# A change to a kernel

A Trainium2 kernel in raw Bass. Each change is traced through the code before it is run; then its result is given, and at the end why.

## The inputs

From the reference program:

~~~python
kernel_name = 'mk_lm_tower_d1_tok_ids768_r4_7f8bb7'
~~~

The reference program's inputs, by name, type and shape:

~~~text
x: int32 [4, 1024]
L0_tok_W: float32 [8000, 192]
L0_attn_ln_w: float32 [192]
L0_attn_ln_b: float32 [192]
L0_attn_in_proj_w: float32 [768, 192]
L0_attn_conv_w: float32 [384, 1, 4]
L0_attn_conv_b: float32 [384]
L0_attn_x_proj_w: float32 [80, 384]
L0_attn_dt_proj_w: float32 [384, 48]
L0_attn_dt_proj_b: float32 [384]
L0_attn_A_log: float32 [384, 16]
L0_attn_D_param: float32 [384]
L0_attn_out_proj_w: float32 [192, 384]
L0_ffn_ln_gamma: float32 [192]
L0_ffn_ln_beta: float32 [192]
L0_ffn_router_w: float32 [192, 8]
L0_ffn_w1: float32 [8, 192, 768]
L0_ffn_w2: float32 [8, 768, 192]
~~~

## The kernel

This version passes the check below. Parts that the changes do not touch are left out, as marked.

~~~python
from contextlib import ExitStack
import numpy as np
import concourse.bass as bass
from concourse import mybir
F32 = mybir.dt.float32
BF16 = mybir.dt.bfloat16
U32 = mybir.dt.uint32
I32 = mybir.dt.int32
ALU = mybir.AluOpType
ACT = mybir.ActivationFunctionType
AX_X = mybir.AxisListType.X
P = 128
VOCAB = 8000
D = 192
DH = D - P
DI = 384
MT = DI // P
N = 16
TAPS = 4
R = 48
BATCH, SEQ = 4, 1024
TOK = BATCH * SEQ
CH = 512
TPC = CH // P
HALVES = SEQ // CH
NCH = TOK // CH
GT = TOK // P
DFF, E = 768, 8
FT = DFF // P
EPS = 1e-5
DT0, B0, C0, XR = 0, 64, 96, 112
CG = 2
ROW_ID, ROW_W, ROW_E, ROW = D, D + 1, D + 3, D + 5
TS = 256
TT = TS // P
LIST = TOK + TS
PAD_ROW = E * LIST
NT = 40
assert (2 * TOK + E * (TS - 1)) // TS < NT and NT % 4 == 0
HALO = TAPS - 1
HS = 4
AHEAD = 3
PAST = 0x7FFFFFFF
EXP_LN = "natural_log_exp_and_others"
ORDER = ["pre TA", "pre TB", "post OUT0", "pre IN0", "post OUT1", "pre IN1", "pre IN2", "pre CONV0",
         "post TA", "post TB", "pre CONV1", "pre CONV2", "post LOGITS", "pre RES0", "pre XP", "pre RES1",
         "pre RES2", "pre DT0", "pre DT1", "pre DT2", "post RANKS"]
USES = len(ORDER)
PRE = [x[4:] for x in ORDER if x.startswith("pre ")]
POST = [x[5:] for x in ORDER if x.startswith("post ")]
def bank_of(b, i):
    return i % 2, b * USES + i // 2
def pre_use(b, r, what):
    if isinstance(b, int) and 2 * b + r < 2:
        return bank_of(0, (2 * b + r) * len(PRE) + PRE.index(what))
    return bank_of(b, 2 * len(PRE) + (r - 2) * USES + ORDER.index("pre " + what))
def post_use(b, r, what):
    if isinstance(b, int) and 2 * b + r >= NCH - 2:
        return bank_of(0, 2 * len(PRE) + (NCH - 2) * USES + (2 * b + r - NCH + 2) * len(POST) + POST.index(what))
    return bank_of(b, 2 * len(PRE) + r * USES + ORDER.index("post " + what))
def settle(eng, passed):
    eng.sem_inc(passed, 1)
def mamba_moe(nc, ids, emb, c128, ident_d, sel_d, before_d, w_in, w_x, w_dt, w_out, router_w, w1, w2,
              out, c_scratch, lists):
    with ExitStack() as ctx:
        def sb(name, shape, dt=F32, stack=ctx):
            return stack.enter_context(nc.sbuf_tensor(name, shape, dt))
        def ps(name, shape, stack=ctx):
            return stack.enter_context(nc.psum_tensor(name, shape, F32))
        def sem(name):
            return ctx.enter_context(nc.semaphore(name))
# ... lines 72 to 86 left out
        pre_norm, post_norm = Norm("pre"), Norm("post")
# ... lines 88 to 107 left out
        at = 11
# ... lines 109 to 125 left out
        def layer_norm_power(pool, w, k):
            pool.wait_ge(w.var_ready, k + 1)
            nc.gpsimd.tensor_tensor(w.rstd[:, :], w.var_eps[:, :], minus_half[:, :], ALU.pow)\
                .then_inc(w.rstd_done, 1)
# ... lines 130 to 136 left out
        with ExitStack() as mctx:
# ... lines 138 to 157 left out
            sp_one = sb("sp_one", [P, MT, CH], F32, mctx)
            delta = sb("delta", [P, 2, MT, CH], F32, mctx)
            du = sb("du", [P, 2, MT, CH], F32, mctx)
# ... lines 161 to 166 left out
            before = sb("before", [P, P], F32, mctx)
# ... lines 168 to 205 left out
            silu_done = sem("silu_done")
            rows_ready = sem("rows_ready")
            split_step = sem("split_step")
            parts_ready = sem("parts_ready")
            c_stored = sem("c_stored")
            c_loaded = [sem(f"c_loaded{k}") for k in range(2)]
            nabs_done = sem("nabs_done")
            exp_done = sem("exp_done")
            one_done = sem("one_done")
            ln_done = sem("ln_done")
            sp_step = sem("sp_step")
            delta_ready = sem("delta_ready")
            du_ready = sem("du_ready")
            b_bc_ready = sem("b_bc_ready")
            dbu_ready = sem("dbu_ready")
# ... lines 221 to 240 left out
            def no(b, r):
                return b * 2 + r
# ... lines 243 to 291 left out
            def _(pool):
# ... lines 293 to 305 left out
                for g in range(GT):
                    if g in (0, TPC):
                        pool.wait_ge(h_zero, 1 if g == 0 else 2)
                    nc.gpsimd.indirect_dma_start(
                        h_all[:, g, :], None, emb, bass.IndirectOffsetOnAxis(ids_sb[:, g:g + 1].bitcast(U32), 0),
                        bounds_check=VOCAB - 1, oob_is_err=False).then_inc(gathered[min(g // TPC, 2)], 16)
                pool.wait_ge(half_ready, 1)
                for k in range(4):
                    layer_norm_power(pool, pre_norm, k)
# ... lines 315 to 319 left out
                def scan_chunk(b, r, first=False, last=False):
                    c, s = no(b, r), r % 2
                    for n in range(N):
                        q = c * N + n
                        if n == 0 and not first:
                            pool.wait_ge(slots_ready, c)
                        if n % CG == 0:
                            g = n // CG
                            pool.wait_ge(c_loaded[g % 2], 16 * (N // CG // 2 * c + g // 2 + 1))
                            settle(pool, passed)
                        pool.wait_ge(scanned, MT * (q + 1) + 2)
                        if s == 0:
                            settle(pool, passed)
                            nc.gpsimd.tensor_copy(h_last[:, :, n:n + 1], hst[:, n % 2, :, CH - 1:CH])\
                                .then_inc(last_saved, 1)
                        pool.wait_ge(hc_added, q + 1)
                        nc.gpsimd.tensor_tensor(hc[:, n % HS, :, :], hst[:, n % 2, :, :],
                                                c_bc[:, (n // CG) % 2, n % CG:n % CG + 1, :].broadcast_to([P, MT, CH]),
                                                ALU.mult).then_inc(hc_ready, 1)
                        if not last and n in (5, 8):
                            layer_norm_power(pool, pre_norm, 2 * (c + 2) + (n == 8))
                        if not first and n in (3, 4):
                            layer_norm_power(pool, post_norm, 2 * (c - 1) + (n == 4))
                        if not first and 6 <= n < 14:
                            scatter(b, r - 2, n - 6)
                scan_chunk(0, 0, first=True)
                with pool.Fori(0, BATCH - 1) as b:
                    scan_chunk(b, 1)
                    scan_chunk(b, 2)
                scan_chunk(BATCH - 1, 1, last=True)
                pool.wait_ge(slots_ready, NCH)
                for k in range(2 * TPC):
                    scatter(BATCH - 1, 0, k)
                for step in range(2):
                    layer_norm_power(pool, post_norm, 2 * (NCH - 1) + step)
                pool.wait_ge(slots_ready, NCH + 1)
                for k in range(2 * TPC):
                    scatter(BATCH - 1, 1, k)
                pool.wait_ge(scattered[0], 16 * 2 * TPC * BATCH)
                pool.wait_ge(scattered[1], 16 * 2 * TPC * (BATCH + 1))
            @block.scalar
            def _(act):
                act.wait_ge(weights_in, 16 * 11)
                nc.scalar.preload_act_table_set(EXP_LN)
                nc.scalar.activation(a_exp[:, :, :], a_log, ACT.Exp).then_inc(a_exp_done, 1)
                act.wait_ge(a_exp_done, 1)
                nc.scalar.mul(a_neg[:, :, :], a_exp[:, :, :], -1.0).then_inc(a_ready, 1)
                act.wait_ge(a_ready, 1)
                def evacuate(b, r, u, dst, r0=0, r1=P, **kw):
                    k, uses = pre_use(b, r, u)
                    act.wait_ge(filled[k], uses + 1)
                    func = ACT.Identity if kw else ACT.Copy
                    nc.scalar.activation(dst, work[k][r0:r1, :], func, **kw).then_inc(freed[k], 1)
# ... lines 373 to 381 left out
                def norm_out(b, r):
                    evacuate(b, r, "TA", xn_a[:, :], scale=ln_w[0], bias=ln_b[0])
                    evacuate(b, r, "TB", xn_b[:, :], 0, DH, scale=ln_w[1], bias=ln_b[1])
                def xin_out(b, r, m):
                    if m == 0:
                        act.wait_ge(halo_ready, no(b, r) + 1)
                    evacuate(b, r, f"IN{m}", xin[:, m, HALO:HALO + CH])
                def gres_out(b, r, m):
                    evacuate(b, r, f"RES{m}", gres[:, r % 2, m, :])
                def conv_out(b, r, m):
                    evacuate(b, r, f"CONV{m}", u_sb[:, r % 2, m, :], bias=conv_b[:, m, :])
                def silus(b, r, gate_chunk):
                    k, uses = pre_use(b, r, "CONV2")
                    act.wait_ge(freed[k], uses + 2)
                    nc.scalar.activation(u_sb[:, r % 2, :, :], u_sb[:, r % 2, :, :], ACT.Silu).then_inc(silu_done, 1)
                    if gate_chunk:
                        nc.scalar.activation(gres[:, 1 - r % 2, :, :], gres[:, 1 - r % 2, :, :], ACT.Silu)\
                            .then_inc(silu_done, 1)
                    nc.scalar.preload_act_table_set(EXP_LN)
                def rows_out(b, r):
                    c = no(b, r)
                    k, uses = pre_use(b, r, "XP")
                    act.wait_ge(filled[k], uses + 1)
                    nc.scalar.activation(b_rows[:, :], work[k][B0:B0 + N, :], ACT.Copy).then_inc(rows_ready, 1)
                    if not (isinstance(c, int) and c == 0):
                        act.wait_ge(c_stored, 16 * c)
                    nc.scalar.activation(c_rows[:, :], work[k][C0:C0 + N, :], ACT.Copy).then_inc(rows_ready, 1)
                    evacuate(b, r, "XP", dt_sb[:, :], DT0, DT0 + R)
                def dt_out(b, r):
                    for m in range(MT):
                        evacuate(b, r, f"DT{m}", delta[:, r % 2, m, :], bias=dt_b[:, m, :])
                def softplus_exp(b, r):
                    act.wait_ge(nabs_done, no(b, r) + 1)
                    nc.scalar.activation(du[:, r % 2, :, :], du[:, r % 2, :, :], ACT.Exp).then_inc(exp_done, 1)
                def softplus_ln(b, r):
                    act.wait_ge(sp_step, 2 * no(b, r) + 1)
                    nc.scalar.activation(sp_one[:, :, :], sp_one[:, :, :], ACT.Ln).then_inc(ln_done, 1)
                def scan_chunk(b, r, first=False, last=False):
                    c, s = no(b, r), r % 2
                    act.wait_ge(delta_ready, c + 1)
                    for n in range(N):
                        for m in range(MT):
                            i = (c * N + n) * MT + m
                            act.wait_ge(scanned, i + 1)
                            nc.scalar.activation(decay[:, (n * MT + m) % 2, :], delta[:, s, m, :], ACT.Exp,
                                                 scale=a_neg[:, m, n:n + 1]).then_inc(decay_ready, 1)
                        if last and n == 3:
                            nc.scalar.activation(gres[:, s, :, :], gres[:, s, :, :], ACT.Silu).then_inc(silu_done, 1)
                            nc.scalar.preload_act_table_set(EXP_LN)
                        if not first and n == 8:
                            post_norm_out(b, r - 1)
                        if not first and n == 11:
                            router_exp(b, r - 1)
                        if last:
                            continue
                        if n == 3:
                            norm_out(b, r + 1)
                        if n in (4, 5, 6):
                            xin_out(b, r + 1, n - 4)
                        if n in (7, 8, 9):
                            conv_out(b, r + 1, n - 7)
                        if n == 9:
                            silus(b, r + 1, True)
                        if n == 10:
                            gres_out(b, r + 1, 0)
                        if n == 11:
                            rows_out(b, r + 1)
                            gres_out(b, r + 1, 1)
                        if n == 12:
                            gres_out(b, r + 1, 2)
                        if n == 13:
                            dt_out(b, r + 1)
                        if n == 14:
                            softplus_exp(b, r + 1)
                        if n == 15:
                            softplus_ln(b, r + 1)
                norm_out(0, 0)
                for m in range(MT):
                    xin_out(0, 0, m)
                for m in range(MT):
                    conv_out(0, 0, m)
                silus(0, 0, False)
                gres_out(0, 0, 0)
                rows_out(0, 0)
                gres_out(0, 0, 1)
                gres_out(0, 0, 2)
                dt_out(0, 0)
                softplus_exp(0, 0)
                softplus_ln(0, 0)
                scan_chunk(0, 0, first=True)
                with act.Fori(0, BATCH - 1) as b:
                    scan_chunk(b, 1)
                    scan_chunk(b, 2)
                scan_chunk(BATCH - 1, 1, last=True)
                post_norm_out(BATCH - 1, 1)
                router_exp(BATCH - 1, 1)
            @block.tensor
            def _(pe):
                pe.wait_ge(weights_in, 16 * 11)
                pe.wait_ge(diag_ready, 1)
                def claim(use):
                    k, uses = use
                    pe.wait_ge(freed[k], uses + 1)
                    return k
                def moved(b, r, u):
                    k, uses = pre_use(b, r, u)
                    pe.wait_ge(freed[k], uses + 2)
                def turn(b, r):
                    pe.wait_ge(pre_norm.norm_done, 2 * no(b, r) + 2)
                    for u, c0, rows in (("TA", 0, P), ("TB", P, DH)):
                        k = claim(pre_use(b, r, u))
                        settle(pe, passed)
                        for i in range(TPC):
                            mm = nc.tensor.transpose(work[k][0:rows, i * P:(i + 1) * P],
                                                     x1[:, i, c0:c0 + rows], ident[:, :])
                        mm.then_inc(filled[k], 1)
                def project_in(b, r, u, m):
                    if u == "IN0":
                        moved(b, r, "TA")
                        moved(b, r, "TB")
                    k = claim(pre_use(b, r, u))
                    nc.tensor.matmul(work[k][:, :], w_in_a[:, m * P:(m + 1) * P], xn_a[:, :], start=True, stop=False)
                    nc.tensor.matmul(work[k][:, :], w_in_b[:, m * P:(m + 1) * P], xn_b[:, :], start=False, stop=True)\
                        .then_inc(filled[k], 1)
                def convolve(b, r, m):
                    moved(b, r, f"IN{m}")
                    k = claim(pre_use(b, r, f"CONV{m}"))
                    for tap in range(TAPS):
                        mm = nc.tensor.matmul(work[k][:, :], conv_diag[:, m, tap, :], xin[:, m, tap:tap + CH],
                                              start=(tap == 0), stop=(tap == TAPS - 1))
                    mm.then_inc(filled[k], 1)
                def project_x(b, r):
                    c = no(b, r)
                    pe.wait_ge(silu_done, 2 * c + 1)
                    k = claim(pre_use(b, r, "XP"))
                    for m in range(MT):
                        mm = nc.tensor.matmul(work[k][0:XR, :], w_x_sb[:, m, :], u_sb[:, r % 2, m, :],
                                              start=(m == 0), stop=(m == MT - 1))
                    mm.then_inc(filled[k], 1)
                def project_dt(b, r):
                    moved(b, r, "XP")
                    for m in range(MT):
                        k = claim(pre_use(b, r, f"DT{m}"))
                        nc.tensor.matmul(work[k][:, :], w_dt_sb[:, m * P:(m + 1) * P], dt_sb[:, :],
                                         start=True, stop=True).then_inc(filled[k], 1)
                def post_turn(b, r):
                    pe.wait_ge(post_norm.norm_done, 2 * no(b, r) + 2)
                    for what, c0, rows in (("TA", 0, P), ("TB", P, DH)):
                        k = claim(post_use(b, r, what))
                        settle(pe, passed)
                        for i in range(TPC):
                            mm = nc.tensor.transpose(work[k][0:rows, i * P:(i + 1) * P],
                                                     row[:, r % 2, i, c0:c0 + rows], ident[:, :])
                        mm.then_inc(filled[k], 1)
                def route(b, r):
                    for what in ("TA", "TB"):
                        k, uses = post_use(b, r, what)
                        pe.wait_ge(freed[k], uses + 2)
                    k = claim(post_use(b, r, "LOGITS"))
                    for i in range(TPC):
                        for part, (xm, rt) in enumerate(((xm_a, router_a), (xm_b, router_b))):
                            mm = nc.tensor.matmul(work[k][:, i * E:(i + 1) * E], xm[:, i * P:(i + 1) * P], rt[:, :],
                                                  start=(part == 0), stop=(part == 1))
                    mm.then_inc(filled[k], 1)
                def rank(b, r):
                    pe.wait_ge(picked, no(b, r) + 1)
                    k = claim(post_use(b, r, "RANKS"))
                    both = pick[:, 2, :, :].rearrange("p i e -> p (i e)")
                    nc.tensor.matmul(work[k][:, 0:TPC * E], before[:, :], both, start=True, stop=True)
                    nc.tensor.matmul(work[k][:, TPC * E:2 * TPC * E], ones[:, :], both, start=True, stop=True)\
                        .then_inc(filled[k], 1)
                def project_out(b, r, pair):
                    pe.wait_ge(gated, no(b, r) + 1)
                    k = claim(post_use(b, r, f"OUT{pair}"))
                    for i in range(2):
                        t = (2 * pair + i) * P
                        for m in range(MT):
                            mm = nc.tensor.matmul(work[k][:, i * D:(i + 1) * D], yg[:, m, t:t + P],
                                                  w_out_sb[:, m, :], start=(m == 0), stop=(m == MT - 1))
                    mm.then_inc(filled[k], 1)
                def broadcast_b(b, r, n):
                    if n >= N:
                        r, n = r + 1, n - N
                    c = no(b, r)
                    if n == 0:
                        pe.wait_ge(parts_ready, c + 1)
                    pe.wait_ge(dbu_ready, c * N + n + 1)
                    nc.tensor.matmul(b_bc[:, :], sel[:, n, :], b_parts[:, r % 2, :], start=True, stop=True)\
                        .then_inc(b_bc_ready, 1)
                def skip(b, r):
                    c = no(b, r)
                    if not (isinstance(c, int) and c == 0):
                        pe.wait_ge(gated, c)
                    for m in range(MT):
                        nc.tensor.matmul(y_ps[:, m, :], d_diag[:, m, :], u_sb[:, r % 2, m, :], start=True, stop=False)
                def scan_chunk(b, r, first=False, last=False):
                    c = no(b, r)
                    if first:
                        for n in range(AHEAD):
                            broadcast_b(b, r, n)
                    for n in range(N):
                        if n == 0:
                            broadcast_b(b, r, AHEAD)
                            skip(b, r)
                        pe.wait_ge(hc_ready, c * N + n + 3)
                        for m in range(MT):
                            mm = nc.tensor.matmul(y_ps[:, m, :], ident[:, :], hc[:, n % HS, m, :],
                                                  start=False, stop=(n == N - 1))
                        mm.then_inc(hc_added, 1)
                        if n > 0 and not (last and n + AHEAD >= N):
                            broadcast_b(b, r, n + AHEAD)
                        if not last and n == 0:
                            turn(b, r + 1)
                        if not first and n in (1, 2):
                            project_out(b, r - 1, n - 1)
                        if not last and n in (1, 2, 3):
                            project_in(b, r + 1, f"IN{n - 1}", n - 1)
                        if not last and n == 4:
                            convolve(b, r + 1, 0)
                        if not first and n == 5:
                            post_turn(b, r - 1)
                        if not last and n in (5, 6):
                            convolve(b, r + 1, n - 4)
                        if not first and n == 7:
                            route(b, r - 1)
                        if not last and n == 7:
                            project_in(b, r + 1, "RES0", MT)
                        if not last and n == 8:
                            project_x(b, r + 1)
                            project_in(b, r + 1, "RES1", MT + 1)
                        if not last and n == 9:
                            project_in(b, r + 1, "RES2", MT + 2)
                        if not last and n == 10:
                            project_dt(b, r + 1)
                        if not first and n == 11:
                            rank(b, r - 1)
                turn(0, 0)
                for m in range(MT):
                    project_in(0, 0, f"IN{m}", m)
                for m in range(MT):
                    convolve(0, 0, m)
                project_in(0, 0, "RES0", MT)
                project_x(0, 0)
                project_in(0, 0, "RES1", MT + 1)
                project_in(0, 0, "RES2", MT + 2)
                project_dt(0, 0)
                scan_chunk(0, 0, first=True)
                with pe.Fori(0, BATCH - 1) as b:
                    scan_chunk(b, 1)
                    scan_chunk(b, 2)
                scan_chunk(BATCH - 1, 1, last=True)
                for pair in range(TPC // 2):
                    project_out(BATCH - 1, 1, pair)
# ... lines 635 to 638 left out
            def _(dve):
# ... lines 640 to 646 left out
                dve.wait_ge(start_ready, 1)
                nc.vector.memset(b_parts[:, :, :], 0.0)
                nc.vector.memset(xin[:, :, 0:HALO], 0.0).then_inc(halo_ready, 1)
                for reads in (scanned, last_saved, hc_ready):
                    nc.vector.sem_inc(reads, 2)
                nc.vector.sem_inc(hc_added, HS)
                for reads in (*freed, dbu_ready):
                    nc.vector.sem_inc(reads, 1)
                dve.wait_ge(weights_in, 16 * 11)
                for m in range(MT):
                    for tap in range(TAPS):
                        nc.vector.tensor_scalar(conv_diag[:, m, tap, :], ident[:, :], conv_w[:, m, tap:tap + 1],
                                                None, ALU.mult)
                    last_diag = nc.vector.tensor_scalar(d_diag[:, m, :], ident[:, :], d_par[:, m, :], None, ALU.mult)
                last_diag.then_inc(diag_ready, 1)
                x1_tiles = [x1[:, i, :] for i in range(TPC)]
                def norm_source(b, r):
                    return [h_all[:, bass.ds((no(b, r)) * TPC + i, 1), :].rearrange("p a d -> p (a d)")
                            if not isinstance(b, int) else h_all[:, no(b, r) * TPC + i, :] for i in range(TPC)]
                def norm_stats(b, r, step):
                    layer_norm_stats(dve, pre_norm, norm_source(b, r) if step == 0 else x1_tiles, 2 * no(b, r) + step)
                def norm_apply(b, r, step):
                    if step == 0 and not (isinstance(b, int) and no(b, r) == 0):
                        pb, pr = (b, r - 1)
                        k, uses = pre_use(pb, pr, "TB")
                        dve.wait_ge(filled[k], uses + 1)
                    layer_norm_apply(dve, pre_norm, norm_source(b, r) if step == 0 else x1_tiles, x1_tiles,
                                     2 * no(b, r) + step)
                def next_halo(b, r):
                    k, uses = pre_use(b, r - 1, "CONV2")
                    dve.wait_ge(filled[k], uses + 1)
                    settle(dve, passed)
                    if r % 2:
                        nc.vector.tensor_copy(xin[:, :, 0:HALO], xin[:, :, CH:CH + HALO]).then_inc(halo_ready, 1)
                    else:
                        nc.vector.memset(xin[:, :, 0:HALO], 0.0).then_inc(halo_ready, 1)
                def split_b(b, r):
                    c, s = no(b, r), r % 2
                    dve.wait_ge(rows_ready, 2 * c + 1)
                    nc.vector.tensor_copy(b_part[:, 0, :], b_rows[:, :])
                    nc.vector.tensor_copy(b_parts[0:N, s, :], b_rows[:, :]).then_inc(split_step, 1)
                    dve.wait_ge(split_step, 4 * c + 1)
                    nc.vector.tensor_tensor(b_rows[:, :], b_rows[:, :], b_part[:, 0, :], ALU.subtract)\
                        .then_inc(split_step, 1)
                    dve.wait_ge(split_step, 4 * c + 2)
                    nc.vector.tensor_copy(b_part[:, 1, :], b_rows[:, :])
                    nc.vector.tensor_copy(b_parts[32:32 + N, s, :], b_rows[:, :]).then_inc(split_step, 1)
                    dve.wait_ge(split_step, 4 * c + 3)
                    nc.vector.tensor_tensor(b_rows[:, :], b_rows[:, :], b_part[:, 1, :], ALU.subtract)\
                        .then_inc(split_step, 1)
                    dve.wait_ge(split_step, 4 * c + 4)
                    nc.vector.tensor_copy(b_parts[64:64 + N, s, :], b_rows[:, :]).then_inc(parts_ready, 1)
                def softplus_abs(b, r):
                    c, s = no(b, r), r % 2
                    for m in range(MT):
                        k, uses = pre_use(b, r, f"DT{m}")
                        dve.wait_ge(freed[k], uses + 2)
                    nc.vector.scalar_tensor_tensor(du[:, s, :, :], delta[:, s, :, :], -1.0, delta[:, s, :, :],
                                                   ALU.mult, ALU.min).then_inc(nabs_done, 1)
                def softplus_mid(b, r):
                    c, s = no(b, r), r % 2
                    dve.wait_ge(exp_done, c + 1)
                    nc.vector.tensor_scalar(sp_one[:, :, :], du[:, s, :, :], 1.0, None, ALU.add).then_inc(one_done, 1)
                    dve.wait_ge(one_done, c + 1)
                    nc.vector.scalar_tensor_tensor(du[:, s, :, :], sp_one[:, :, :], 1.0, du[:, s, :, :],
                                                   ALU.subtract, ALU.subtract).then_inc(sp_step, 1)
                    dve.wait_ge(sp_step, 2 * c + 1)
                    nc.vector.scalar_tensor_tensor(delta[:, s, :, :], delta[:, s, :, :], 0.0, du[:, s, :, :],
                                                   ALU.max, ALU.subtract).then_inc(sp_step, 1)
                def softplus_end(b, r):
                    c, s = no(b, r), r % 2
                    dve.wait_ge(ln_done, c + 1)
                    dve.wait_ge(sp_step, 2 * c + 2)
                    nc.vector.tensor_tensor(delta[:, s, :, :], delta[:, s, :, :], sp_one[:, :, :], ALU.add)\
                        .then_inc(delta_ready, 1)
                    dve.wait_ge(delta_ready, c + 1)
                    dve.wait_ge(silu_done, 2 * c + 1)
                    nc.vector.tensor_tensor(du[:, s, :, :], delta[:, s, :, :], u_sb[:, s, :, :], ALU.mult)\
                        .then_inc(du_ready, 1)
                def post_norm_source(b, r):
                    if isinstance(b, int):
                        return [h_all[:, no(b, r) * TPC + i, :] for i in range(TPC)]
                    return [h_all[:, bass.ds(no(b, r) * TPC + i, 1), :].rearrange("p a d -> p (a d)")
                            for i in range(TPC)]
                def post_norm_first(b, r):
                    for pair in range(TPC // 2):
                        k, uses = post_use(b, r, f"OUT{pair}")
                        dve.wait_ge(freed[k], uses + 2)
                    settle(dve, passed)
                    layer_norm_stats(dve, post_norm, post_norm_source(b, r), 2 * no(b, r))
                def post_norm_mid(b, r):
                    c = no(b, r)
                    x3_tiles = [x3[:, i, :] for i in range(TPC)]
                    layer_norm_apply(dve, post_norm, post_norm_source(b, r), x3_tiles, 2 * c)
                    h = h_all[:, bass.ds(c * TPC, TPC), :]
                    nc.vector.tensor_tensor(h, h, x3[:, :, :], ALU.add).then_inc(residual_added, 1)
                    layer_norm_stats(dve, post_norm, x3_tiles, 2 * c + 1)
                def post_norm_last(b, r):
                    c, s = no(b, r), r % 2
                    if not (isinstance(c, int) and c == 0):
                        dve.wait_ge(scattered[s], 16 * 2 * TPC * (b + (r + 1) // 2))
                    layer_norm_apply(dve, post_norm, [x3[:, i, :] for i in range(TPC)],
                                     [row[:, s, i, 0:D] for i in range(TPC)], 2 * c + 1)
                def router_max(b, r):
                    c = no(b, r)
                    k, uses = post_use(b, r, "LOGITS")
                    dve.wait_ge(filled[k], uses + 1)
                    logits = work[k][:, 0:TPC * E].rearrange("p (i e) -> p i e", e=E)
                    nc.vector.tensor_reduce(col[:, 0, :], logits, AX_X, ALU.max).then_inc(soft_step, 1)
                    dve.wait_ge(soft_step, 2 * c + 1)
                    nc.vector.tensor_tensor(prob[:, 0, :, :], logits,
                                            col[:, 0, :].unsqueeze(2).broadcast_to([P, TPC, E]),
                                            ALU.subtract).then_inc(soft_step, 1)
                    dve.wait_ge(soft_step, 2 * c + 2)
                    settle(dve, freed[k])
# ... lines 762 to 829 left out
                def add_out(b, r, pair):
                    k, uses = post_use(b, r, f"OUT{pair}")
                    dve.wait_ge(filled[k], uses + 1)
                    h = h_all[:, bass.ds(no(b, r) * TPC + 2 * pair, 2), :]
                    nc.vector.tensor_tensor(h, h, work[k][:, 0:2 * D].rearrange("p (a d) -> p a d", a=2),
                                            ALU.add).then_inc(freed[k], 1)
                def scan_chunk(b, r, first=False, last=False):
                    c, s = no(b, r), r % 2
# ... lines 838 to 840 left out
                    for n in range(N):
# ... lines 842 to 844 left out
                        nc.vector.tensor_tensor(
                            dbu[:, n % 2, :, :], du[:, s, :, :],
                            b_bc[:, :].rearrange("p (a t) -> p a t", a=1).broadcast_to([P, MT, CH]),
                            ALU.mult).then_inc(dbu_ready, 1)
                        dve.wait_ge(dbu_ready, q + 2)
                        dve.wait_ge(hc_ready, q + 1)
                        if s == 0:
# ... lines 852 to 854 left out
                            init = 0.0 if s == 0 else h_last[:, m, n:n + 1]
                            nc.vector.tensor_tensor_scan(hst[:, n % 2, m, :], decay[:, (n * MT + m) % 2, :],
                                                         dbu[:, n % 2, m, :], init, ALU.mult, ALU.add)\
                                .then_inc(scanned, 1)
                        if not first and n == 1:
                            gate(b, r - 1)
                        if not first and n in (3, 4):
                            add_out(b, r - 1, n - 3)
                        if not first:
                            if n == 4:
                                post_norm_first(b, r - 1)
                            if n == 5:
                                post_norm_mid(b, r - 1)
                            if n == 6:
                                post_norm_last(b, r - 1)
                            if n == 9:
                                router_max(b, r - 1)
                            if n == 12:
                                choose(b, r - 1)
                            if n == 14:
                                find_slots(b, r - 1)
                        if last:
                            continue
                        if n == 5:
                            norm_stats(b, r + 2, 0)
                        if n == 7:
                            norm_apply(b, r + 2, 0)
                            norm_stats(b, r + 2, 1)
                        if n == 10:
                            norm_apply(b, r + 2, 1)
                        if n == 10:
                            next_halo(b, r + 2)
                        if n == 12:
                            split_b(b, r + 1)
                        if n == 13:
                            softplus_abs(b, r + 1)
                        if n == 14:
                            softplus_mid(b, r + 1)
                    if not last:
                        softplus_end(b, r + 1)
                for k in range(2):
                    dve.wait_ge(gathered[k], 16 * TPC)
                    for step in range(2):
                        norm_stats(0, k, step)
                        norm_apply(0, k, step)
                    if k == 0:
                        dve.wait_ge(weights_in, 16 * 11)
                next_halo(0, 1)
                split_b(0, 0)
                softplus_abs(0, 0)
                softplus_mid(0, 0)
                softplus_end(0, 0)
                dve.wait_ge(gathered[2], 16 * (GT - 2 * TPC))
                scan_chunk(0, 0, first=True)
                with dve.Fori(0, BATCH - 1) as b:
                    scan_chunk(b, 1)
# ... lines 911 to 952 left out
        with ExitStack() as fctx:
# ... lines 954 to 978 left out
            FP = FT // 2
# ... lines 980 to 1076 left out
                def turn(q, i):
                    j = q * 4 + i
                    pe.wait_ge(xt_in[i], q * 16 + 16)
                    pe.wait_ge(xt_moved, j + 1)
                    settle(pe, passed)
                    for t in range(TT):
                        nc.tensor.transpose(tr[i % 2][:, t * P:(t + 1) * P], xt[:, i, t, 0:P], ident[:, :])
                        mm = nc.tensor.transpose(tr[i % 2][0:DH, TS + t * P:TS + (t + 1) * P], xt[:, i, t, P:D],
                                                 ident[:, :])
                    mm.then_inc(turned, 1)
# ... lines 1087 to 1152 left out
def kernel(**inputs):
# ... lines 1154 to 1196 left out
    for name, x in arrays.items():
        fed[name] = np.ascontiguousarray(x)
        args.append(nc.dram_tensor(name, x.shape, mybir.dt.from_np(x.dtype), kind="ExternalInput").ap())
    out = nc.dram_tensor("out", (TOK, D), F32, kind="ExternalOutput").ap()
    c_scratch = nc.dram_tensor("c_scratch", (HALVES, N, CH), F32, kind="Internal").ap()
    lists = nc.dram_tensor("lists", ((E * LIST + TS), ROW), F32, kind="Internal").ap()
# ... lines 1203 to 1206 left out
~~~

## The check

Each version is built for the chip and then run in the instruction-level simulator with its race detector on. The run must end, and the outputs must be finite and agree with the reference within bounds. A version can fail by a data race, a semaphore race, a deadlock, NaN or inf, wrong values, a read of memory that it has not written, or a refusal by the build. The simulator fills memory that was never written with NaN and refuses most reads of bytes that still belong to an earlier tile. The race detector takes semaphore waits and drains, with what follows from them, as order. Queue order serves between TensorE's matmuls and transposes, except in the row-tile case below; on another engine it does not order a compute instruction's write after an earlier compute instruction's read, whatever the distance. It also counts as data races, when nothing orders them, two engines on one PSUM bank and 32-partition quadrant, reads included; two matmuls from different row tiles of one tiling mode into one bank and quadrant; and two Pool instructions in which different Q7 cores both read or both write the same 16 partitions, the cores being counted from each operand's start partition. A wait on an engine's compute instruction covers its earlier compute instructions. Most reads of SBUF or PSUM bytes last written under another tensor's name are refused, padding included.

## Change 1, to the kernel above

~~~diff
--- before.py
+++ after.py
@@ -42,22 +42,37 @@
 AHEAD = 3
 PAST = 0x7FFFFFFF
 EXP_LN = "natural_log_exp_and_others"
-ORDER = ["pre TA", "pre TB", "post OUT0", "pre IN0", "post OUT1", "pre IN1", "pre IN2", "pre CONV0",
-         "post TA", "post TB", "pre CONV1", "pre CONV2", "post LOGITS", "pre RES0", "pre XP", "pre RES1",
-         "pre RES2", "pre DT0", "pre DT1", "pre DT2", "post RANKS"]
+ORDER = ["pre CONV0", "pre CONV1", "pre CONV2", "post OUT0", "post OUT1", "pre RES0", "pre RES1", "pre XP",
+         "pre RES2", "pre DT0", "pre DT1", "pre DT2", "post TA", "post TB", "post LOGITS", "early TA", "early TB",
+         "early IN0", "early IN1", "post RANKS", "early IN2"]
 USES = len(ORDER)
+EARLY = [x[6:] for x in ORDER if x.startswith("early ")]
 PRE = [x[4:] for x in ORDER if x.startswith("pre ")]
 POST = [x[5:] for x in ORDER if x.startswith("post ")]
+assert len(ORDER) == len(EARLY) + len(PRE) + len(POST)
+EMPTY = ("RANKS",)
+FIRST_USE = len(POST) - len(EMPTY)
+FIRST_SCAN = 2 * len(EARLY) + len(PRE)
 def bank_of(b, i):
     return i % 2, b * USES + i // 2
 def pre_use(b, r, what):
-    if isinstance(b, int) and 2 * b + r < 2:
-        return bank_of(0, (2 * b + r) * len(PRE) + PRE.index(what))
-    return bank_of(b, 2 * len(PRE) + (r - 2) * USES + ORDER.index("pre " + what))
+    k = 2 * b + r if isinstance(b, int) else 2
+    if what in EARLY:
+        if k == 0:
+            return bank_of(0, FIRST_USE + EARLY.index(what))
+        if k == 1:
+            return bank_of(0, FIRST_USE + len(EARLY) + len(PRE) + EARLY.index(what))
+        at = ORDER.index("early " + what)
+        return bank_of(b, FIRST_SCAN + (r - 2) * USES + at)
+    if k == 0:
+        return bank_of(0, FIRST_USE + len(EARLY) + PRE.index(what))
+    if k == 1:
+        return bank_of(0, FIRST_USE + 2 * len(EARLY) + len(PRE) + PRE.index(what))
+    return bank_of(b, FIRST_SCAN + (r - 1) * USES + ORDER.index("pre " + what))
 def post_use(b, r, what):
     if isinstance(b, int) and 2 * b + r >= NCH - 2:
-        return bank_of(0, 2 * len(PRE) + (NCH - 2) * USES + (2 * b + r - NCH + 2) * len(POST) + POST.index(what))
-    return bank_of(b, 2 * len(PRE) + r * USES + ORDER.index("post " + what))
+        return bank_of(0, FIRST_SCAN + (NCH - 1) * USES + (2 * b + r - NCH + 2) * len(POST) + POST.index(what))
+    return bank_of(b, FIRST_SCAN + (r + 1) * USES + ORDER.index("post " + what))
 def settle(eng, passed):
     eng.sem_inc(passed, 1)
 def mamba_moe(nc, ids, emb, c128, ident_d, sel_d, before_d, w_in, w_x, w_dt, w_out, router_w, w1, w2,
@@ -209,7 +224,7 @@
             parts_ready = sem("parts_ready")
             c_stored = sem("c_stored")
             c_loaded = [sem(f"c_loaded{k}") for k in range(2)]
-            nabs_done = sem("nabs_done")
+            abs_done = sem("abs_done")
             exp_done = sem("exp_done")
             one_done = sem("one_done")
             ln_done = sem("ln_done")
@@ -336,10 +351,10 @@
                         nc.gpsimd.tensor_tensor(hc[:, n % HS, :, :], hst[:, n % 2, :, :],
                                                 c_bc[:, (n // CG) % 2, n % CG:n % CG + 1, :].broadcast_to([P, MT, CH]),
                                                 ALU.mult).then_inc(hc_ready, 1)
-                        if not last and n in (5, 8):
-                            layer_norm_power(pool, pre_norm, 2 * (c + 2) + (n == 8))
-                        if not first and n in (3, 4):
-                            layer_norm_power(pool, post_norm, 2 * (c - 1) + (n == 4))
+                        if not last and n in (4, 6):
+                            layer_norm_power(pool, pre_norm, 2 * (c + 2) + (n == 6))
+                        if not first and n in (7, 9):
+                            layer_norm_power(pool, post_norm, 2 * (c - 1) + (n == 9))
                         if not first and 6 <= n < 14:
                             scatter(b, r - 2, n - 6)
                 scan_chunk(0, 0, first=True)
@@ -411,8 +426,15 @@
                     for m in range(MT):
                         evacuate(b, r, f"DT{m}", delta[:, r % 2, m, :], bias=dt_b[:, m, :])
                 def softplus_exp(b, r):
-                    act.wait_ge(nabs_done, no(b, r) + 1)
-                    nc.scalar.activation(du[:, r % 2, :, :], du[:, r % 2, :, :], ACT.Exp).then_inc(exp_done, 1)
+                    c, s = no(b, r), r % 2
+                    for m in range(MT):
+                        k, uses = pre_use(b, r, f"DT{m}")
+                        act.wait_ge(freed[k], uses + 2)
+                    nc.scalar.activation(du[:, s, :, :], delta[:, s, :, :], ACT.Abs).then_inc(abs_done, 1)
+                    act.wait_ge(abs_done, c + 1)
+                    nc.scalar.activation(du[:, s, :, :], du[:, s, :, :], ACT.Exp, scale=-1.0).then_inc(exp_done, 1)
+                    act.wait_ge(exp_done, c + 1)
+                    nc.scalar.activation(sp_one[:, :, :], du[:, s, :, :], ACT.Copy, bias=1.0).then_inc(one_done, 1)
                 def softplus_ln(b, r):
                     act.wait_ge(sp_step, 2 * no(b, r) + 1)
                     nc.scalar.activation(sp_one[:, :, :], sp_one[:, :, :], ACT.Ln).then_inc(ln_done, 1)
@@ -428,33 +450,30 @@
                         if last and n == 3:
                             nc.scalar.activation(gres[:, s, :, :], gres[:, s, :, :], ACT.Silu).then_inc(silu_done, 1)
                             nc.scalar.preload_act_table_set(EXP_LN)
-                        if not first and n == 8:
+                        if not first and n == 12:
                             post_norm_out(b, r - 1)
-                        if not first and n == 11:
+                        if not first and n == 14:
                             router_exp(b, r - 1)
                         if last:
                             continue
-                        if n == 3:
-                            norm_out(b, r + 1)
-                        if n in (4, 5, 6):
-                            xin_out(b, r + 1, n - 4)
-                        if n in (7, 8, 9):
-                            conv_out(b, r + 1, n - 7)
-                        if n == 9:
+                        if n in (3, 4, 5):
+                            conv_out(b, r + 1, n - 3)
+                        if n == 5:
                             silus(b, r + 1, True)
-                        if n == 10:
-                            gres_out(b, r + 1, 0)
+                        if n in (7, 8, 10):
+                            gres_out(b, r + 1, (7, 8, 10).index(n))
+                        if n == 8:
+                            rows_out(b, r + 1)
                         if n == 11:
-                            rows_out(b, r + 1)
-                            gres_out(b, r + 1, 1)
+                            dt_out(b, r + 1)
+                            softplus_exp(b, r + 1)
                         if n == 12:
-                            gres_out(b, r + 1, 2)
-                        if n == 13:
-                            dt_out(b, r + 1)
+                            softplus_ln(b, r + 1)
                         if n == 14:
-                            softplus_exp(b, r + 1)
+                            norm_out(b, r + 2)
                         if n == 15:
-                            softplus_ln(b, r + 1)
+                            for m in range(MT):
+                                xin_out(b, r + 2, m)
                 norm_out(0, 0)
                 for m in range(MT):
                     xin_out(0, 0, m)
@@ -462,12 +481,15 @@
                     conv_out(0, 0, m)
                 silus(0, 0, False)
                 gres_out(0, 0, 0)
+                gres_out(0, 0, 1)
                 rows_out(0, 0)
-                gres_out(0, 0, 1)
                 gres_out(0, 0, 2)
                 dt_out(0, 0)
                 softplus_exp(0, 0)
                 softplus_ln(0, 0)
+                norm_out(0, 1)
+                for m in range(MT):
+                    xin_out(0, 1, m)
                 scan_chunk(0, 0, first=True)
                 with act.Fori(0, BATCH - 1) as b:
                     scan_chunk(b, 1)
@@ -582,6 +604,8 @@
                     for n in range(N):
                         if n == 0:
                             broadcast_b(b, r, AHEAD)
+                            if not last:
+                                convolve(b, r + 1, 0)
                             skip(b, r)
                         pe.wait_ge(hc_ready, c * N + n + 3)
                         for m in range(MT):
@@ -590,41 +614,49 @@
                         mm.then_inc(hc_added, 1)
                         if n > 0 and not (last and n + AHEAD >= N):
                             broadcast_b(b, r, n + AHEAD)
-                        if not last and n == 0:
-                            turn(b, r + 1)
-                        if not first and n in (1, 2):
-                            project_out(b, r - 1, n - 1)
-                        if not last and n in (1, 2, 3):
-                            project_in(b, r + 1, f"IN{n - 1}", n - 1)
-                        if not last and n == 4:
-                            convolve(b, r + 1, 0)
-                        if not first and n == 5:
-                            post_turn(b, r - 1)
-                        if not last and n in (5, 6):
-                            convolve(b, r + 1, n - 4)
-                        if not first and n == 7:
-                            route(b, r - 1)
-                        if not last and n == 7:
-                            project_in(b, r + 1, "RES0", MT)
-                        if not last and n == 8:
-                            project_x(b, r + 1)
-                            project_in(b, r + 1, "RES1", MT + 1)
-                        if not last and n == 9:
-                            project_in(b, r + 1, "RES2", MT + 2)
-                        if not last and n == 10:
-                            project_dt(b, r + 1)
-                        if not first and n == 11:
-                            rank(b, r - 1)
+                        if not first:
+                            if n in (3, 4):
+                                project_out(b, r - 1, n - 3)
+                            if n == 9:
+                                post_turn(b, r - 1)
+                            if n == 11:
+                                route(b, r - 1)
+                        if not last:
+                            if n in (1, 2):
+                                convolve(b, r + 1, n)
+                            if n in (4, 5, 7):
+                                m = (4, 5, 7).index(n)
+                                project_in(b, r + 1, f"RES{m}", MT + m)
+                            if n == 6:
+                                project_x(b, r + 1)
+                            if n == 8:
+                                project_dt(b, r + 1)
+                            if n == 12:
+                                turn(b, r + 2)
+                            if n in (13, 14):
+                                project_in(b, r + 2, f"IN{n - 13}", n - 13)
+                        if n == 14:
+                            if first:
+                                k = claim(post_use(b, r - 1, "RANKS"))
+                                pe.sem_inc(filled[k], 1)
+                                pe.sem_inc(freed[k], 1)
+                            else:
+                                rank(b, r - 1)
+                        if not last and n == 15:
+                            project_in(b, r + 2, "IN2", 2)
                 turn(0, 0)
                 for m in range(MT):
                     project_in(0, 0, f"IN{m}", m)
                 for m in range(MT):
                     convolve(0, 0, m)
                 project_in(0, 0, "RES0", MT)
+                project_in(0, 0, "RES1", MT + 1)
                 project_x(0, 0)
-                project_in(0, 0, "RES1", MT + 1)
                 project_in(0, 0, "RES2", MT + 2)
                 project_dt(0, 0)
+                turn(0, 1)
+                for m in range(MT):
+                    project_in(0, 1, f"IN{m}", m)
                 scan_chunk(0, 0, first=True)
                 with pe.Fori(0, BATCH - 1) as b:
                     scan_chunk(b, 1)
@@ -650,8 +682,11 @@
                 for reads in (scanned, last_saved, hc_ready):
                     nc.vector.sem_inc(reads, 2)
                 nc.vector.sem_inc(hc_added, HS)
-                for reads in (*freed, dbu_ready):
-                    nc.vector.sem_inc(reads, 1)
+                nc.vector.sem_inc(dbu_ready, 1)
+                for k in range(2):
+                    had = len(range(k, FIRST_USE, 2))
+                    nc.vector.sem_inc(filled[k], had)
+                    nc.vector.sem_inc(freed[k], had + 1)
                 dve.wait_ge(weights_in, 16 * 11)
                 for m in range(MT):
                     for tap in range(TAPS):
@@ -696,17 +731,8 @@
                         .then_inc(split_step, 1)
                     dve.wait_ge(split_step, 4 * c + 4)
                     nc.vector.tensor_copy(b_parts[64:64 + N, s, :], b_rows[:, :]).then_inc(parts_ready, 1)
-                def softplus_abs(b, r):
-                    c, s = no(b, r), r % 2
-                    for m in range(MT):
-                        k, uses = pre_use(b, r, f"DT{m}")
-                        dve.wait_ge(freed[k], uses + 2)
-                    nc.vector.scalar_tensor_tensor(du[:, s, :, :], delta[:, s, :, :], -1.0, delta[:, s, :, :],
-                                                   ALU.mult, ALU.min).then_inc(nabs_done, 1)
                 def softplus_mid(b, r):
                     c, s = no(b, r), r % 2
-                    dve.wait_ge(exp_done, c + 1)
-                    nc.vector.tensor_scalar(sp_one[:, :, :], du[:, s, :, :], 1.0, None, ALU.add).then_inc(one_done, 1)
                     dve.wait_ge(one_done, c + 1)
                     nc.vector.scalar_tensor_tensor(du[:, s, :, :], sp_one[:, :, :], 1.0, du[:, s, :, :],
                                                    ALU.subtract, ALU.subtract).then_inc(sp_step, 1)
@@ -858,40 +884,36 @@
                                 .then_inc(scanned, 1)
                         if not first and n == 1:
                             gate(b, r - 1)
-                        if not first and n in (3, 4):
-                            add_out(b, r - 1, n - 3)
                         if not first:
+                            if n in (6, 7):
+                                add_out(b, r - 1, n - 6)
+                            if n == 7:
+                                post_norm_first(b, r - 1)
+                            if n == 9:
+                                post_norm_mid(b, r - 1)
+                            if n == 10:
+                                post_norm_last(b, r - 1)
+                            if n == 13:
+                                router_max(b, r - 1)
+                            if n == 15:
+                                choose(b, r - 1)
+                        if not last:
                             if n == 4:
-                                post_norm_first(b, r - 1)
+                                norm_stats(b, r + 2, 0)
                             if n == 5:
-                                post_norm_mid(b, r - 1)
-                            if n == 6:
-                                post_norm_last(b, r - 1)
-                            if n == 9:
-                                router_max(b, r - 1)
+                                norm_apply(b, r + 2, 0)
+                                norm_stats(b, r + 2, 1)
+                            if n == 8:
+                                norm_apply(b, r + 2, 1)
+                                next_halo(b, r + 2)
+                            if n == 11:
+                                split_b(b, r + 1)
                             if n == 12:
-                                choose(b, r - 1)
+                                softplus_mid(b, r + 1)
                             if n == 14:
-                                find_slots(b, r - 1)
-                        if last:
-                            continue
-                        if n == 5:
-                            norm_stats(b, r + 2, 0)
-                        if n == 7:
-                            norm_apply(b, r + 2, 0)
-                            norm_stats(b, r + 2, 1)
-                        if n == 10:
-                            norm_apply(b, r + 2, 1)
-                        if n == 10:
-                            next_halo(b, r + 2)
-                        if n == 12:
-                            split_b(b, r + 1)
-                        if n == 13:
-                            softplus_abs(b, r + 1)
-                        if n == 14:
-                            softplus_mid(b, r + 1)
-                    if not last:
-                        softplus_end(b, r + 1)
+                                softplus_end(b, r + 1)
+                    if not first:
+                        find_slots(b, r - 1)
                 for k in range(2):
                     dve.wait_ge(gathered[k], 16 * TPC)
                     for step in range(2):
@@ -901,7 +923,6 @@
                         dve.wait_ge(weights_in, 16 * 11)
                 next_halo(0, 1)
                 split_b(0, 0)
-                softplus_abs(0, 0)
                 softplus_mid(0, 0)
                 softplus_end(0, 0)
                 dve.wait_ge(gathered[2], 16 * (GT - 2 * TPC))
~~~

### Trace

1. The diff, hunk by hunk.
 - Bank plan: ORDER is rearranged, EARLY is split out, and `pre_use`/`post_use` are renumbered over `work[0..1]`, `filled` and `freed`.
 - `nabs_done` becomes `abs_done`.
 - Pool: norm powers move to n=4,6 (pre) and n=7,9 (post).
 - ScalarE: `softplus_exp` now does Abs, Exp and the +1 on `du` and `sp_one`. Evacuations move, and `norm_out`/`xin_out` serve chunk c+2.
 - TensorE: `convolve` moves to n=0,1,2, `turn`/`project_in` for c+2 go to n=12..15, `rank` goes to n=14, and the first chunk gets a stub for RANKS.
 - VectorE start: `filled[k]` and `freed[k]` are seeded.
 - VectorE: `softplus_abs` is removed, the scan tasks move, and `find_slots` goes behind the n loop.

2. Numbering. ORDER has CONV0..2 = 0..2, OUT0/1 = 3,4, RES0, RES1, XP, RES2 = 5..8, DT = 9..11, post TA, TB, LOGITS = 12..14, early TA, TB, IN0, IN1 = 15..18, RANKS = 19, IN2 = 20. FIRST_USE = 6-1 = 5 and FIRST_SCAN = 20. Chunk 0 has early 5..9 and pre 10..19. Chunk 1 has early 20..24 and pre 25..34. Scan 0 continues with 35..38, RANKS 39 and IN2 40. Scan 1 starts at 20+21 = 41. Scan 6 covers 146..166, and the last post uses start at 20+7*21 = 167. There is no gap or overlap.

3. Seeds. `had` is 3 for bank 0 (uses 0,2,4) and 2 for bank 1 (1,3). Use 5 is bank 1, uses=2: the claim needs `freed` 3, seeded 3. Use 6 is bank 0, uses=3: it needs 4, seeded 4. `filled[k]` is raised before `freed[k]` on the same queue, and TensorE claims on `freed` before its own fill, so no wait is met ambiguously.

4. RANKS stub in scan 0: use 39 is bank 1, uses 19. `claim` needs `freed[1]` 20, meaning IN0 (use 37) is evacuated, so its fill has landed before `pe.sem_inc(filled[k], 1)`. Ordered.

5. Removed waits. `softplus_abs` waited for the three DT evacuations; `softplus_exp` now waits `freed[k], uses + 2` for each. The `exp_done` wait has moved to ScalarE before the Copy, and VectorE waits `one_done`. Is `sp_one` rewritten while `softplus_end` of the previous chunk reads it? ScalarE passed `act.wait_ge(delta_ready, c + 1)` at the start of the scan, and that increment sits on the add in `softplus_end` that reads `sp_one`. `du[:, s]` of the older chunk was read by dbu instructions that the `scanned` waits cover. Both close. Copy with the immediate bias 1.0 is fp32 in SBUF, so the operands are plain.

6. Moved buffers. `xin_out` for c+2 at n=15 waits `halo_ready`, which `next_halo` raises at n=8 after CONV2 of c+1 is filled, so the convolutions have read `xin`. `norm_apply(b, r + 2, 0)` waits for TB of c+1 before it rewrites `x1`. Scan 6 handles a phantom chunk 8, whose source in `h_all` is declared in left-out lines. The old code also normed it, but the transposes and projections of it are new. Its results feed no printed output.

7. Bank waits in a middle scan, against the decay, scan and broadcast loop. TensorE n=4 claims RES0 (5), which needs OUT0 freed at VectorE n=6. That needs broadcast 6, issued at TensorE n=3. n=5 needs OUT1 freed at VectorE n=7, with broadcast 7 issued at n=4. n=7 claims RES2 after RES1 is freed at ScalarE n=8; broadcast 8 was issued at n=5. n=8 claims DT2 after DT0 is freed at ScalarE n=11; broadcast 11 is issued at n=8 ahead of `project_dt`. n=9 waits for `post_norm_last` at VectorE n=10, which has its broadcast from n=7. n=12's early TB needs LOGITS freed at VectorE n=13, broadcast at n=10. All of these advance.

8. The tail. TensorE at n issues `broadcast_b(b, r, n + AHEAD)` before the moved tasks. For n=14, n+3 = 17 becomes r+1, n=1, and the wait is `dbu_ready >= (c+1)*16 + 2`. The printed seed is 1, so counting in chunk 0 17 dbus must be done, indices 0..16. This fits the buffer: `b_bc[:, :]` is single, and broadcast 17 must follow the dbu that read broadcast 16. dbu 16 is the dbu of n=0 in the next VectorE `scan_chunk`.

9. Can VectorE reach that dbu in scan 0? With `first=True`, neither `choose` nor `find_slots` runs there, so after n=15 it enters scan 1 and computes dbu 16. TensorE passes n=14, does the stub and goes on. Scan 0 closes.

10. Scan 1 (b=0, r=1, c=1). TensorE n=13 waits for `dbu_ready >= 33`, which is 32 dbus, the last at VectorE n=15; its n=14 work (`softplus_end`) depends on ScalarE n=12, so that passes. TensorE n=14 then stops at `pe.wait_ge(dbu_ready, c * N + n + 1)` with c=2, n=1, value 34: 33 dbus, so the first dbu of scan 2. Behind it in the same queue stands `rank(b, r - 1)`, which fills RANKS of chunk 0.

11. VectorE in scan 1 does n=15, then `choose`, and after the loop `if not first: find_slots(b, r - 1)`. The body of `find_slots` is left out. RANKS is filled from `pick` only after `picked`, and its bank has to be read and freed by the routing code after that. In the printed schedule the only routing step left after `choose` is `find_slots`. Without a wait on that fill, its read would have been a race in the passing code.

12. Is the old order free of this? There `rank` stood at n=11 behind broadcast 14, which needs dbu 13, and `find_slots` at VectorE n=14 came later. No crossing existed. Now `find_slots` waits for `rank`, `rank` is queued behind broadcast 17, broadcast 17 waits for the next chunk's dbu 0, and that dbu is queued behind `find_slots`. The cycle is closed.

13. Could another engine release it? `dbu_ready` is raised only by VectorE's dbu multiply and the seed of 1; the diff adds no increment. Left-out lines before the n loop run after `find_slots` of the preceding call. Pool and ScalarE feed neither semaphore in the printed lines. Nothing breaks the cycle.

14. Weighing. Numbering, seeds and softplus waits close. The tail of scan 1 forms a certain cycle between TensorE and VectorE on every schedule, with only the RANKS wait inside `find_slots` inferred. The forecast is that scan 0 completes and the run stops near the end of scan 1, before any output.

Verdict before the run: it deadlocks (chance of passing: 5 in 100).

### Result

The version deadlocked.

~~~text
DeadlockException: Deadlock detected!
simulate(): machine quiescent with 17 timeline(s) still parked — deadlock:
  Core 0: DVE waits for ACT, ACT waits for PE, PE waits for DVE.
  The program has branches, so an instruction said to be still to come may never run.
  Core 0: DVE is stuck at I-3740 (TensorScalarPtr, kernel.py:882): decay_ready (Sem148) is 48 and must be >= 49. ACT I-1483 (Activation, kernel.py:448) would add 1, but comes 5 instructions after I-1463, where ACT is stuck; 143 more instructions would add to it.
  Core 0: ACT is stuck at I-1463 (Activation, kernel.py:387): work_filled0 (Sem124) is 20 and must be >= 21. PE I-2545 (Matmult, kernel.py:526) would add 1, but comes 2 instructions after I-2542, where PE is stuck; 27 more instructions would add to it.
  Core 0: PE is stuck at I-2542 (Matmult, kernel.py:591): dbu_ready (Sem147) is 18 and must be >= 19. DVE I-3734 (TensorTensor, kernel.py:871) adds 1 on each pass of its loop, and DVE is stuck in that loop at I-3740; 47 more instr
~~~

## Trying a fix

VectorE has dbu 0 to 16 behind it (18 with the seed) and needs decay 49, chunk 1's first. ScalarE owes that decay, but is still in scan 0 at n=15: `xin_out` for IN2, use 40, bank 0, wants `work_filled0` 21. TensorE would fill it two instructions later, but is held in `broadcast_b`: `dbu_ready` 19 is broadcast 18, which needs dbu 17, behind VectorE's missing decay. So step 9's closing of scan 0 is wrong: moving `project_in` for IN2 to n=15, behind that broadcast, set this off. The message is cut after that. The same slip stands at n=14: `rank` sits behind broadcast 17, and `find_slots` likely waits for `rank`, as steps 10 to 12 say. Both fills must precede these two broadcasts; earlier broadcasts must stay, since `project_dt` needs 11 issued first.

~~~diff
--- before.py
+++ after.py
@@ -613,5 +613,5 @@
                                                   start=False, stop=(n == N - 1))
                         mm.then_inc(hc_added, 1)
-                        if n > 0 and not (last and n + AHEAD >= N):
+                        if 0 < n < N - 2 and not (last and n + AHEAD >= N):
                             broadcast_b(b, r, n + AHEAD)
                         if not first:
@@ -645,4 +645,6 @@
                         if not last and n == 15:
                             project_in(b, r + 2, "IN2", 2)
+                        if not last and n >= N - 2:
+                            broadcast_b(b, r, n + AHEAD)
                 turn(0, 0)
                 for m in range(MT):
~~~

At n=14 the stub or `rank` now needs only IN0 evacuated and `picked`, both reachable with broadcasts 15 and 16 issued. IN2 then needs IN1 freed and broadcast 17 needs dbu 16, neither of which needs a decay of the next chunk. Broadcast order and counts are unchanged, and the last scan issued none at these steps. The remaining risk is what the early stop hid: races in the moved router and norm code, much of it left out, and the phantom chunk. Chance of passing: 77 in 100.

The patched version passed the check.

The run confirms that moving the two late broadcasts behind these fills ends the hang, and it ran in the simulator, not on a chip. The n=14 half rests on a guess at the left-out `find_slots` and was not tested alone. "Both fills must precede these two broadcasts" is too strong: IN2 still follows broadcast 17. The reason given for keeping the earlier broadcasts in place reaches only up to broadcast 11. Given up is issuing broadcasts 17 and 18 ahead of `rank` and IN2.

## Why change 1 failed

An in-order queue must not hold a fill behind a wait that can be met only after that fill has been consumed, whichever engines stand between the two; here ScalarE consumes IN2 and VectorE meets the wait. The rule comes from the code's in-order waits. In the old schedule the last fill of a `work` bank in a scan was by `rank` at n=11, behind broadcast 14, so no such fill of the scan stood behind a wait for a next-chunk dbu. The waits are real semaphores, so a chip would hang too (not run).

The trace in hindsight. The outcome was forecast, but by another cycle than the one that struck. Step 8 found the right mechanism, a broadcast reaching into the next chunk, but stopped at n=14. Step 9, "Scan 0 closes", is false: the trip n=15 was not traced. Step 14, "scan 0 completes and the run stops near the end of scan 1", is false: TensorE and ScalarE stop in scan 0's n=15, with VectorE in scan 1's n=0. Steps 10 to 13 describe a further cycle through `rank` and `find_slots`; it rests on the left-out body of `find_slots`, is likely, and was not reached by the failing run. The patched version does not have it: `rank` at n=14 now stands ahead of broadcast 17.

To carry over. When work is moved to the last trips of a software-pipelined loop, compute for each trip up to the last which next-chunk value the look-ahead wait in front of it needs, and check, through every engine on the way, that the value can be produced before that work is consumed.
